# A change to a kernel

A Trainium2 kernel in raw Bass. Each change is traced through the code before it is run; then its result is given, and at the end why.

## The inputs

The reference program's inputs, by name, type and shape:

~~~text
x: float32 [64, 128, 128]
ctx_1024: float32 [64, 77, 128]
L0_attn_w_in: float32 [128, 128]
L0_attn_b_in: float32 [128]
L0_attn_conv_w: float32 [128, 128, 3]
L0_attn_conv_b: float32 [128]
L0_attn_A_log: float32 [128, 16]
L0_attn_D: float32 [128]
L0_attn_w_B: float32 [16, 128]
L0_attn_b_B: float32 [16]
L0_attn_w_C: float32 [16, 128]
L0_attn_b_C: float32 [16]
L0_attn_w_d1: float32 [8, 128]
L0_attn_b_d1: float32 [8]
L0_attn_w_d2: float32 [128, 8]
L0_attn_b_d2: float32 [128]
L0_attn_w_out: float32 [128, 128]
L0_attn_b_out: float32 [128]
L0_xattn_Wq: float32 [1024, 128]
L0_xattn_bq: float32 [1024]
L0_xattn_Wkv: float32 [2048, 128]
L0_xattn_bkv: float32 [2048]
L0_xattn_Wo: float32 [128, 1024]
L0_xattn_bo: float32 [128]
L0_ffn_w1: float32 [128, 512]
L0_ffn_b1: float32 [512]
L0_ffn_w2: float32 [512, 128]
L0_ffn_b2: float32 [128]
L1_attn_g1: float32 [128]
L1_attn_Wq: float32 [1024, 128]
L1_attn_Wkv: float32 [128, 128]
L1_attn_Wout: float32 [128, 1024]
L1_attn_g2: float32 [128]
L1_xattn_Wq: float32 [128, 128]
L1_xattn_bq: float32 [128]
L1_xattn_Wk: float32 [128, 128]
L1_xattn_bk: float32 [128]
L1_xattn_Wv: float32 [128, 128]
L1_xattn_bv: float32 [128]
L1_ffn_w1_w: float32 [512, 128]
L1_ffn_w1_s: float32 [512]
L1_ffn_w2_w: float32 [512, 128]
L1_ffn_w2_s: float32 [512]
L1_ffn_h1_w: float32 [512, 512]
L1_ffn_h1_s: float32 [512]
L1_ffn_h2_w: float32 [512, 512]
L1_ffn_h2_s: float32 [512]
L1_ffn_w3_w: float32 [128, 512]
L1_ffn_w3_s: float32 [128]
~~~

## The kernel

This version passes the check below. Parts that the changes do not touch are left out, as marked.

~~~python
from contextlib import ExitStack
import numpy as np
import concourse.bass as bass
from concourse import mybir
F32 = mybir.dt.float32
BF16 = mybir.dt.bfloat16
ALU = mybir.AluOpType
ACT = mybir.ActivationFunctionType
AX = mybir.AxisListType.X
BATCH, SEQ, C, CTX = 64, 128, 128, 77
TOK, CTOK = BATCH * SEQ, BATCH * CTX
EPS = 1e-5
STATES, RANK = 16, 8
HEADS, DH = 16, 64
PAIRS = HEADS // 2
# ... lines 16 to 22 left out
    def step(self, name):
        assert self.steps[self.turn] == name, (self.steps[self.turn], name)
        self.turn = (self.turn + 1) % len(self.steps)
        return self.sem, 1
    def at(self, name, r):
        return self.sem, len(self.steps) * r + self.steps.index(name) + 1
def begun(r):
    return not isinstance(r, int) or r >= 0
def at_columns(eng, first, n):
    return bass.ds(first if isinstance(first, int) else eng.snap(first), n)
def wait_all(eng, *marks):
    marks = [(sem, v if isinstance(v, int) else eng.snap(v)) for sem, v in marks]
    for sem, v in marks:
        eng.wait_ge(sem, v)
def drive(eng, groups, step):
    step(-1, 1, True, False, False)
    step(0, 0, True, True, False)
    step(1, 1, True, True, True)
    with eng.Fori(2, groups - 3, 2) as g:
        step(g, 0, True, True, True)
        step(g + 1, 1, True, True, True)
    step(groups - 2, 0, True, True, True)
    step(groups - 1, 1, False, True, True)
    step(groups, 0, False, False, True)
def ssm_phase(nc, S, W):
    NB = 4
    G = BATCH // NB
    N = NB * SEQ
    SLOTS = STATES
    xres = S["x"]
    with ExitStack() as ctx:
        def sb(name, shape, dt=F32):
            return ctx.enter_context(nc.sbuf_tensor("a_" + name, shape, dt))
        def ps(name, shape=(128, 512), dt=F32):
            return ctx.enter_context(nc.psum_tensor("a_" + name, list(shape), dt))
        def tr(name, steps):
            return Track(nc, ctx, "a_" + name, steps)
        xf = sb("xf", [128, 2, N])
        xt = sb("xt", [128, 2, N])
        xo = sb("xo", [128, 2, N])
# ... lines 63 to 82 left out
        t1 = sb("t1", [128, N])
        t2 = sb("t2", [128, N])
        t3 = sb("t3", [128, N])
        pb = [ps("pb0"), ps("pb1")]
        pc = [ps("pc0"), ps("pc1")]
        py = ps("py")
# ... lines 89 to 91 left out
        load = ctx.enter_context(nc.semaphore("a_load"))
# ... lines 93 to 95 left out
        vf = tr("vf", "sum sub ssum norm csum csub cssum cz clip silu gate relu delta")
        sf = tr("sf", "sq lnv rstd h conv csq clnv crstd e1 ln1 sg1 e2 ln2 sg2 bc hi absz ez lz mid")
        pef = tr("pef", "mean var h conv bc z")
# ... lines 99 to 113 left out
        def unit(g, p, k, lag, main, tail):
            if k >= lag:
                return (g, p, k - lag, SLOTS * g + k - lag) if main else None
            return (g - 1, 1 - p, k - lag + SLOTS, SLOTS * g + k - lag) if tail else None
# ... lines 118 to 414 left out
                            V.tensor_reduce(small[:, 0, :], b4(xf[:, 1 - p, :]), AX, ALU.add).then_inc(*vf.step("sum"))
# ... lines 416 to 436 left out
        def ps(name):
            return ctx.enter_context(nc.psum_tensor("p_" + name, [128, 512], F32))
# ... lines 439 to 443 left out
        made = Track(nc, ctx, "p_made", "wo ao xv f3")
# ... lines 445 to 447 left out
            def _(sp):
                sp.wait_ge(S["background"], 32)
# ... lines 450 to 470 left out
                V.tensor_scalar(cs3[:], S["center"], W["s3"], None, ALU.mult).then_inc(*vmade.step("cs3"))
# ... lines 472 to 484 left out
def cross_phase(nc, S, W):
    NB = 2
    G = BATCH // NB
    N = NB * SEQ
    NC = NB * CTX
    QH = 4
    SLOTS = NB * HEADS // QH
    xres = S["x"]
    with ExitStack() as ctx:
        def sb(name, shape, dt=F32):
            return ctx.enter_context(nc.sbuf_tensor("b_" + name, shape, dt))
        def ps(name):
            return ctx.enter_context(nc.psum_tensor("b_" + name, [128, 512], F32))
        def tr(name, steps):
            return Track(nc, ctx, "b_" + name, steps)
        xf = sb("xf", [128, 2, N])
        cf = sb("cf", [128, 2, NC])
        xt = sb("xt", [128, 2, N])
        xo = sb("xo", [128, 2, N])
        qt = sb("qt", [128, 2, PAIRS, N])
        kt = sb("kt", [128, 2, PAIRS, NB, 2, CTX])
        vv = sb("vv", [CTX, 2, NB, HEADS * DH])
        peak = sb("peak", [128, 4, QH])
        total = sb("total", [128, 4, QH])
        inv = sb("inv", [128, 4, QH])
        e = sb("e", [128, 4, QH * CTX])
        pn = sb("pn", [128, 2, QH * CTX])
        pt_sb = sb("pt_sb", [CTX, 2, QH * SEQ])
        attn = sb("attn", [128, 2, PAIRS, N])
        t2 = sb("t2", [128, N])
        t3 = sb("t3", [128, N])
        pscore = [ps("pscore0"), ps("pscore1")]
        ptr = [ps("ptr0"), ps("ptr1")]
        pattn = ps("pattn")
        pproj = [ps("pproj0"), ps("pproj1")]
        pout = ps("pout")
        load = ctx.enter_context(nc.semaphore("b_load"))
# ... lines 522 to 524 left out
        zeros = tr("zeros", "kt")
# ... lines 526 to 530 left out
        pes = tr("pes", "s")
        pet = tr("pet", "t")
        pea = tr("pea", "a")
# ... lines 534 to 539 left out
        peo = tr("peo", "out var")
        so = tr("so", "sq ln rstd")
        vo = tr("vo", "out")
# ... lines 543 to 546 left out
        def unit(g, p, k, lag, main, tail):
            if k >= lag:
                return (g, p, k - lag, SLOTS * g + k - lag) if main else None
            return (g - 1, 1 - p, k - lag + SLOTS, SLOTS * g + k - lag) if tail else None
        with nc.Block() as block:
# ... lines 552 to 578 left out
            def _(pool):
                gp = nc.gpsimd
                gp.memset(kt[:], 0.0).then_inc(*zeros.step("kt"))
                def step(g, p, front, main, tail):
                    for k in range(SLOTS):
                        if u := unit(g, p, k, 1, main, tail):
                            _, _, j, r = u
                            pool.wait_ge(*vsum.at("inv", r))
                            if begun(r - 2):
                                pool.wait_ge(*pet.at("t", r - 2))
                            gp.tensor_tensor(heads(pn[:, j % 2, :], CTX), heads(e[:, j % 4, :], CTX),
                                             over(inv[:, j % 4, :], CTX), ALU.mult).then_inc(*pnt.step("n"))
                drive(pool, G, step)
# ... lines 592 to 727 left out
            def _(dve):
                V = nc.vector
                def step(g, p, front, main, tail):
                    q = 1 - p
                    for k in range(SLOTS):
                        if u := unit(g, p, k, 4, main, tail):
                            gu, pu, j, r = u
# ... lines 735 to 746 left out
                        if u := unit(g, p, k, 0, main, tail):
                            _, _, j, r = u
                            dve.wait_ge(*pes.at("s", r))
                            scores = heads(pscore[j % 2][:, 0:QH * CTX], CTX)
# ... lines 751 to 770 left out
def gelu_phase(nc, S, W):
    NB = 4
    G = BATCH // NB
    N = NB * SEQ
# ... lines 775 to 777 left out
    with ExitStack() as ctx:
        def sb(name, shape, dt=F32):
            return ctx.enter_context(nc.sbuf_tensor("c_" + name, shape, dt))
        def ps(name):
            return ctx.enter_context(nc.psum_tensor("c_" + name, [128, 512], F32))
        def tr(name, steps):
            return Track(nc, ctx, "c_" + name, steps)
        xf = sb("xf", [128, 2, N])
        xt = sb("xt", [128, 2, N])
        xo = sb("xo", [128, 2, N])
# ... lines 788 to 795 left out
        t1 = sb("t1", [128, N])
        t2 = sb("t2", [128, N])
        t3 = sb("t3", [128, N])
# ... lines 799 to 802 left out
        load = ctx.enter_context(nc.semaphore("c_load"))
# ... lines 804 to 815 left out
        so = tr("so", "sq ln rstd")
        vo = tr("vo", "out")
# ... lines 818 to 820 left out
        peo = tr("peo", "center var")
        def unit(g, k, lag, main, tail):
            if k >= lag:
                return (g, k - lag, FC * g + k - lag) if main else None
            return (g - 1, k - lag + FC, FC * g + k - lag) if tail else None
# ... lines 826 to 837 left out
        with nc.Block() as block:
# ... lines 839 to 861 left out
            def _(pool):
                gp = nc.gpsimd
# ... lines 864 to 879 left out
            def _(pe):
                mm = nc.tensor.matmul
                def step(g, p, main, tail, late):
                    for k in range(FC):
# ... lines 884 to 898 left out
                        if u := unit(g, k, 3, main, tail):
                            gu, j, r = u
                            pu = p if k >= 3 else 1 - p
# ... lines 902 to 908 left out
            def _(act):
# ... lines 910 to 912 left out
                def step(g, p, main, tail, late):
                    for k in range(FC):
# ... lines 915 to 921 left out
                        if u := unit(g, k, 1, main, tail):
# ... lines 923 to 929 left out
                            A(gr[:, j % 2, :], left[:, j % 2, :], ACT.Gelu, bias=quarter[:]
                              ).then_inc(*knots.step("right"))
                        if late and k == 0:
                            act.wait_ge(*peo.at("center", g - 2))
                            A(t2[:], pc[:], ACT.Square).then_inc(*so.step("sq"))
                        if late and k == 2:
                            nc.scalar.preload_act_table_set("natural_log_exp_and_others")
                            act.wait_ge(*peo.at("var", g - 2))
                            A(t3[:], pv[:], ACT.Ln, bias=S["eps"]).then_inc(*so.step("ln"))
                            act.wait_ge(*so.at("ln", g - 2))
                            A(t3[:], t3[:], ACT.Exp, scale=-0.5).then_inc(*so.step("rstd"))
                            nc.scalar.preload_act_table_set("gelu_and_others")
                        if tail and k == 3:
                            act.wait_ge(*pe2.at("o", FC * g - 1))
                            A(ob[:], po[1 - p][:], ACT.Identity, bias=W["b2"]).then_inc(*sobias.step("o"))
                drive3(act, step)
            @block.vector
            def _(dve):
                V = nc.vector
                V.memset(quarter[:], 0.25).then_inc(*set_up.step("quarter"))
                def step(g, p, main, tail, late):
                    for k in range(FC):
                        if u := unit(g, k, 3, main, tail):
# ... lines 953 to 956 left out
                        if u := unit(g, k, 2, main, tail):
                            _, j, r = u
                            dve.wait_ge(*pdiff.at("d", r))
                            V.scalar_tensor_tensor(out=frac[:, j, :], in0=frac[:, j, :], scalar=4.0,
                                                   in1=gr[:, j % 2, :], op0=ALU.mult, op1=ALU.mult
                                                   ).then_inc(*vslope.step("t"))
                        if u := unit(g, k, 0, main, tail):
# ... lines 964 to 978 left out
                        if late and k == 3:
# ... lines 980 to 982 left out
                            V.tensor_tensor(xo[:, p, :], pc[:], t3[:], ALU.mult).then_inc(*vo.step("out"))
                        if tail and k == 3:
# ... lines 985 to 988 left out
                            if begun(g - 2):
                                dve.wait_ge(*peo.at("center", g - 2))
                            V.tensor_tensor(t1[:], ob[:], xt[:, 1 - p, :], ALU.add).then_inc(*vsum.step("s"))
                drive3(dve, step)
def causal_phase(nc, S, W):
# ... lines 994 to 1010 stand in the diff
        xt = sb("xt", [128, 2, N])
        xo = sb("xo", [128, 2, N])
        xn = sb("xn", [128, N])
        u2 = sb("u2", [128, N])
# ... lines 1015 to 1043 stand in the diff
        pen = tr("pen", "n")
        sqt = tr("sqt", "sq")
        vmx = tr("vmx", "max")
# ... lines 1047 to 1063 stand in the diff
                return (g + 1, 1 - p, i, PIECES * (g + 1) + i) if front else None
            i += SLOTS
            if 0 <= i < PIECES:
                return (g, p, i, PIECES * g + i) if main else None
            return None
        with nc.Block() as block:
            @block.sync
            def _(sp):
                def step(g, p, front, main, tail):
                    q = 1 - p
                    if main:
                        here = at_columns(sp, g * N, N)
                        if begun(g - 1):
                            if begun(g - 2):
                                both = [(load_t, 16 * g), vo.at("sum", g - 2)]
                                wait_all(sp, *(both if p == 0 else reversed(both)))
                            else:
                                sp.wait_ge(load_t, 16 * g)
                        sp.dma_start(xt[:, p, :], xres[:, here]).then_inc(load_t, 16)
# ... lines 1083 to 1089 stand in the diff
                    if tail:
                        back = at_columns(sp, (g - 1) * N, N)
                        sp.wait_ge(*vo.at("out", g - 1))
                        sp.dma_start(xres[:, back], xo[:, q, :]).then_inc(store, 16)
# ... lines 1094 to 1139 stand in the diff
                            if begun(r - 2):
                                pe.wait_ge(*vpt.at("unit", r - 2))
                            if i == 0:
                                op = mm(pq[k % 2][:, 0:N], W["ak"], xn[:], start=True, stop=True)
                            else:
                                for j in range(2):
                                    c = 2 * (i - 1) + j
                                    op = mm(pq[k % 2][:, N * j:N * (j + 1)], W["aq"][:, 128 * c:128 * (c + 1)], xn[:],
# ... lines 1148 to 1188 stand in the diff
                A = nc.scalar.activation
                nc.scalar.preload_act_table_set("natural_log_exp_and_others")
                act.wait_ge(*made.at("shift", 0))
# ... lines 1192 to 1219 stand in the diff
                            gu, pu, i, r = u
                            w = N if i == 0 else 2 * N
                            act.wait_ge(*pep.at("p", r))
                            if begun(r - 2):
                                act.wait_ge(*pen.at("n", r - 2))
                            A(sq[:, k % 2, 0:w], pq[k % 2][:, 0:w], ACT.Square).then_inc(*sqt.step("sq"))
                        if u := piece(g, p, k, 1, front, main):
                            gu, pu, i, r = u
                            w = N if i == 0 else 2 * N
                            act.wait_ge(*vmx.at("max", r))
                            s = ln[:, (k - 1) % 2, 0:w]
# ... lines 1231 to 1250 stand in the diff
            @block.vector
# ... lines 1252 to 1262 stand in the diff
                        if u := piece(g, p, k, 2, front, main):
# ... lines 1264 to 1274 stand in the diff
                                                ).then_inc(*vpt.step("unit"))
                        if u := piece(g, p, k, 1, front, main):
                            gu, pu, i, r = u
                            w = N if i == 0 else 2 * N
                            low = 1e-24 if i == 0 else 1e-24 / 256
# ... lines 1280 to 1310 stand in the diff
                            V.tensor_tensor(t1[:], t1[:], xt[:, q, :], ALU.add).then_inc(*vo.step("sum"))
                        if tail and k == 7:
# ... lines 1313 to 1319 stand in the diff
    G = BATCH // NB
    N = NB * SEQ
    NC = NB * CTX
    xres = S["x"]
    with ExitStack() as ctx:
        def sb(name, shape, dt=F32):
            return ctx.enter_context(nc.sbuf_tensor("e_" + name, shape, dt))
        def ps(name):
            return ctx.enter_context(nc.psum_tensor("e_" + name, [128, 512], F32))
        def tr(name, steps):
            return Track(nc, ctx, "e_" + name, steps)
        xf = sb("xf", [128, 2, N])
        cf = sb("cf", [128, 2, NC])
        xt = sb("xt", [128, 2, N])
        xo = sb("xo", [128, 2, N])
        qt = sb("qt", [128, 2, N])
        kt = sb("kt", [128, 2, NC])
        vv = sb("vv", [CTX, 3 * 2, NB * 128])
        e = sb("e", [128, NC])
        pn = sb("pn", [128, NC])
        pt_sb = sb("pt_sb", [CTX, 2, N])
        small = sb("small", [128, 3, NB])
        t2 = sb("t2", [128, N])
        t3 = sb("t3", [128, N])
        pq = ps("pq")
# ... lines 1345 to 1350 left out
        load = ctx.enter_context(nc.semaphore("e_load"))
# ... lines 1352 to 1354 left out
        pef = tr("pef", "q k v")
        sf = tr("sf", "q k")
        vf = tr("vf", "v")
        pem = tr("pem", "s t")
        vm = tr("vm", "max sub sum inv")
        sm = tr("sm", "e p")
        gm = tr("gm", "n")
        peo = tr("peo", "out var")
        so = tr("so", "sq ln rstd")
        vo = tr("vo", "out")
        def heads(ap):
            return ap.rearrange("p (b k) -> p b k", b=NB)
        def over(ap):
            return ap.unsqueeze(2).to_broadcast([128, NB, CTX])
        with nc.Block() as block:
            @block.sync
            def _(sp):
                def step(g, p, front, main, tail):
                    q = 1 - p
                    if main:
                        here = at_columns(sp, g * N, N)
                        if begun(g - 1):
                            sp.wait_ge(*peo.at("out", g - 1))
# ... lines 1378 to 1441 left out
            def _(pool):
                def step(g, p, front, main, tail):
                    if main:
                        pool.wait_ge(*vm.at("inv", g))
                        if begun(g - 1):
                            pool.wait_ge(*pem.at("t", g - 1))
                        nc.gpsimd.tensor_tensor(heads(pn[:]), heads(e[:]), over(small[:, 2, :]), ALU.mult
                                                ).then_inc(*gm.step("n"))
                drive(pool, G, step)
# ... lines 1451 to 1477 left out
            def _(dve):
                V = nc.vector
                def step(g, p, front, main, tail):
                    q = 1 - p
                    if main:
                        dve.wait_ge(*pem.at("s", g))
                        scores = heads(psc[:, 0:NC])
# ... lines 1485 to 1490 left out
                        V.tensor_reduce(small[:, 1, :], heads(e[:]), AX, ALU.add).then_inc(*vm.step("sum"))
# ... lines 1492 to 1503 left out
def ffn_phase(nc, S, W):
    NB = 4
    G = BATCH // NB
    N = NB * SEQ
    SLOTS = 2 * FC
    xres = S["x"]
    with ExitStack() as ctx:
        def sb(name, shape, dt=F32):
            return ctx.enter_context(nc.sbuf_tensor("f_" + name, shape, dt))
        def ps(name):
            return ctx.enter_context(nc.psum_tensor("f_" + name, [128, 512], F32))
        def tr(name, steps):
            return Track(nc, ctx, "f_" + name, steps)
        xf = sb("xf", [128, 2, N])
        xt = sb("xt", [128, 2, N])
        xo = sb("xo", [128, 2, N])
# ... lines 1520 to 1523 left out
        t2 = sb("t2", [128, N])
        t3 = sb("t3", [128, N])
# ... lines 1526 to 1531 left out
        load = ctx.enter_context(nc.semaphore("f_load"))
        load_t = ctx.enter_context(nc.semaphore("f_load_t"))
        store = ctx.enter_context(nc.semaphore("f_store"))
        pef = tr("pef", "ab")
        sf = tr("sf", "tanh")
        vf = tr("vf", "half prod")
        pem = tr("pem", "h")
        sm = tr("sm", "gelu")
        peo = tr("peo", "out var")
        so = tr("so", "sq ln rstd")
        vo = tr("vo", "out")
        with nc.Block() as block:
# ... lines 1544 to 1608 left out
            def _(act):
                A = nc.scalar.activation
                nc.scalar.preload_act_table_set("gelu_and_others")
                def step(g, p, front, main, tail):
                    for k in range(SLOTS):
# ... lines 1614 to 1618 left out
                        if main:
# ... lines 1620 to 1624 left out
                            dst, scale = (hb, W["t1"]) if k < FC else (hc, W["t2"])
# ... lines 1626 to 1671 left out
        made = Track(nc, ctx, "s_made", "p")
        vmade = Track(nc, ctx, "s_vmade", "sel eps bz neg wd cw cb")
        amade = Track(nc, ctx, "s_amade", "a")
        W = S["W"]
        with nc.Block() as block:
            @block.sync
            def _(sp):
                sp.dma_start(S["consts"][:], A["consts"]).then_inc(loaded, 16)
                sp.dma_start(S["wa"][:], A["wa"]).then_inc(loaded, 16)
                sp.dma_start(eye[:], A["eye"]).then_inc(loaded, 16)
                sp.dma_start(d1[:], A["w_d1"]).then_inc(loaded, 16)
                sp.dma_start(d2[:], A["w_d2"]).then_inc(loaded, 16)
                sp.dma_start(bd1[:], A["b_d1"]).then_inc(loaded, 16)
                sp.dma_start(wo[:], A["w_out"]).then_inc(loaded, 16)
                sp.dma_start(S["x"][:], A["x"]).then_inc(loaded, 16)
                sp.dma_start(S["ctx"][:], A["ctx"]).then_inc(S["background"], 16)
                sp.dma_start(S["wb"][:], A["wb"]).then_inc(S["background"], 16)
                sp.wait_ge(loaded, 128)
            @block.tensor
            def _(pe):
                pe.wait_ge(loaded, 128)
                nc.tensor.matmul(pd[:, 0:128], d1[:], d2[:], start=True, stop=True)
                nc.tensor.matmul(pd[:, 128:129], d2[:], bd1[:], start=True, stop=True)
                nc.tensor.matmul(po[:, 0:128], wo[:], S["center"][:], start=True, stop=True)
                nc.tensor.matmul(po[:, 128:129], S["center"][:], W["b_out"], start=True, stop=True
                                 ).then_inc(*made.step("p"))
            @block.scalar
            def _(act):
                act.wait_ge(loaded, 128)
                nc.scalar.activation(S["neg_a"][:], W["A_log"], ACT.Exp).then_inc(*amade.step("a"))
            @block.vector
            def _(dve):
                V = nc.vector
                dve.wait_ge(loaded, 128)
                V.tensor_copy(S["sel"][:], eye[:].unsqueeze(2).to_broadcast([96, 32, 128])).then_inc(*vmade.step("sel"))
                V.memset(S["eps_t"][:], EPS).then_inc(*vmade.step("eps"))
                dve.wait_ge(*made.at("p", 0))
                V.tensor_tensor(S["b_delta"], pd[:, 128:129], W["b_d2"], ALU.add).then_inc(*vmade.step("bz"))
                dve.wait_ge(*amade.at("a", 0))
                V.tensor_scalar(S["neg_a"][:], S["neg_a"][:], -1.0, None, ALU.mult).then_inc(*vmade.step("neg"))
                V.tensor_copy(S["w_delta"][:], pd[:, 0:128]).then_inc(*vmade.step("wd"))
                V.tensor_copy(S["cw_out"][:], po[:, 0:128]).then_inc(*vmade.step("cw"))
                V.tensor_copy(S["c_bout"], po[:, 128:129]).then_inc(*vmade.step("cb"))
                dve.wait_ge(*vmade.at("cb", 0))
# ... lines 1716 to 1720 left out
            def _(sp):
                sp.wait_ge(S["background"], 32)
                sp.dma_start(out, S["x"][:]).then_inc(stored, 16)
                sp.wait_ge(stored, 16)
# ... lines 1725 to 1734 left out
    at, out = 0, {}
# ... lines 1736 to 1740 left out
    ctx = ExitStack()
    with ctx:
        def sb(name, shape, dt=F32):
            return ctx.enter_context(nc.sbuf_tensor(name, shape, dt))
        S, W = {}, {}
# ... lines 1746 to 1748 left out
        S["ctx"] = sb("ctx", [128, CTOK])
# ... lines 1750 to 1785 left out
    I = {k: _np.asarray(v) for k, v in inputs.items()}
# ... lines 1787 to 1816 left out
    center = one - f(1 / 128)
# ... lines 1818 to 1825 left out
    given, A = {}, {}
# ... lines 1827 to 1829 left out
        A[name] = nc.dram_tensor("in_" + name, a.shape, _mybir.dt.from_np(a.dtype), kind="ExternalInput").ap()
# ... lines 1831 to 1834 left out
~~~

## The check

Each version is built for the chip and then run in the instruction-level simulator with its race detector on. The run must end, and the outputs must be finite and agree with the reference within bounds. A version can fail by a data race, a semaphore race, a deadlock, NaN or inf, wrong values, a read of memory that it has not written, or a refusal by the build. The simulator fills memory that was never written with NaN and refuses most reads of bytes that still belong to an earlier tile. The race detector takes semaphore waits and drains, with what follows from them, as order. Queue order serves between TensorE's matmuls and transposes, except in the row-tile case below; on another engine it does not order a compute instruction's write after an earlier compute instruction's read, whatever the distance. It also counts as data races, when nothing orders them, two engines on one PSUM bank and 32-partition quadrant, reads included; two matmuls from different row tiles of one tiling mode into one bank and quadrant; and two Pool instructions in which different Q7 cores both read or both write the same 16 partitions, the cores being counted from each operand's start partition. A wait on an engine's compute instruction covers its earlier compute instructions. Most reads of SBUF or PSUM bytes last written under another tensor's name are refused, padding included.

## Change 1, to the kernel above

~~~diff
--- before.py
+++ after.py
@@ -994,17 +994,18 @@
     NB = 2
     G = BATCH // NB
     N = NB * SEQ
-    QH = 4
-    SLOTS = NB * HEADS // QH
+    SLOTS = 8
+    UNITS = SLOTS // 2
+    QP = PAIRS // 2
     PIECES = 1 + PAIRS // 2
-    LAG0 = 2
+    LAG0 = 3
     SHIFT = 30
     xres = S["x"]
     with ExitStack() as ctx:
         def sb(name, shape, dt=F32):
             return ctx.enter_context(nc.sbuf_tensor("d_" + name, shape, dt))
-        def ps(name):
-            return ctx.enter_context(nc.psum_tensor("d_" + name, [128, 512], F32))
+        def ps(name, width=512):
+            return ctx.enter_context(nc.psum_tensor("d_" + name, [128, width], F32))
         def tr(name, steps):
             return Track(nc, ctx, "d_" + name, steps)
         xf = sb("xf", [128, 2, N])
@@ -1015,29 +1016,29 @@
         u3 = sb("u3", [128, N])
         sq = sb("sq", [128, 2, 2 * N])
         ln = sb("ln", [128, 2, 2 * N])
-        kn = sb("kn", [128, 2, 2, N])
+        kn = sb("kn", [128, 2, N])
         qn = sb("qn", [128, 2, PAIRS, N])
-        vx = sb("vx", [128, 2, NB, 3 * DH])
-        mask = sb("mask", [128, QH, SEQ], BF16)
-        ident = sb("ident", [128, 128], BF16)
+        vv = sb("vv", [128, 2, NB, DH])
+        ones = sb("ones", [128, DH])
+        keep = sb("keep", [128, SEQ])
         shift = sb("shift", [128, 1])
-        pr = sb("pr", [128, 2, QH * SEQ])
-        den = sb("den", [128, 2, 2 * SEQ])
+        pr = sb("pr", [128, 2, 2, QP * SEQ])
+        den = sb("den", [128, QP * SEQ])
         attn = sb("attn", [128, 2, PAIRS, N])
         t1 = sb("t1", [128, N])
         t2 = sb("t2", [128, N])
         t3 = sb("t3", [128, N])
-        pscore = [ps("pscore0"), ps("pscore1")]
+        pscore = ps("pscore", 1024)
         pattn = ps("pattn")
+        pden = ps("pden")
         pq = [ps("pq0"), ps("pq1")]
         pn = ps("pn")
-        pl = ps("pl")
-        pout = ps("pout")
+        pm = ps("pm")
         load = ctx.enter_context(nc.semaphore("d_load"))
         load_t = ctx.enter_context(nc.semaphore("d_load_t"))
         store = ctx.enter_context(nc.semaphore("d_store"))
-        made = tr("made", "ones zeros mask ident shift")
-        pef = tr("pef", "center var v")
+        made = tr("made", "ones shift full keep")
+        pef = tr("pef", "var v")
         sf = tr("sf", "sq ln rstd")
         vf = tr("vf", "xn v")
         pep = tr("pep", "p")
@@ -1047,17 +1048,18 @@
         spt = tr("spt", "ln rstd")
         vpt = tr("vpt", "unit")
         pes = tr("pes", "s")
-        ext = tr("ext", "e")
+        ext = tr("ext", "e0 e1")
+        gmt = tr("gmt", "m0 m1")
         pea = tr("pea", "a")
-        sdt = tr("sdt", "lo hi inv")
-        vat = tr("vat", "lo hi")
+        sdt = tr("sdt", "ln inv")
+        vat = tr("vat", "n")
         peo = tr("peo", "out var center var2")
         so = tr("so", "sq ln rstd sq2 ln2 rstd2")
         vo = tr("vo", "norm sum out")
-        def unit(g, p, k, lag, main, tail):
-            if k >= lag:
-                return (g, p, k - lag, SLOTS * g + k - lag) if main else None
-            return (g - 1, 1 - p, k - lag + SLOTS, SLOTS * g + k - lag) if tail else None
+        def unit(g, p, j, lag, main, tail):
+            if j >= lag:
+                return (g, p, j - lag, UNITS * g + j - lag) if main else None
+            return (g - 1, 1 - p, j - lag + UNITS, UNITS * g + j - lag) if tail else None
         def piece(g, p, k, lag, front, main):
             i = k - LAG0 - lag
             if 0 <= i < PIECES:
@@ -1083,7 +1085,7 @@
                     if front and not (isinstance(g, int) and g + 2 >= G):
                         ahead = at_columns(sp, (g + 2) * N, N)
                         if begun(g):
-                            wait_all(sp, (load, 16 * g + 32), pef.at("center", g))
+                            wait_all(sp, (load, 16 * g + 32), vf.at("xn", g))
                         else:
                             sp.wait_ge(load, 16)
                         sp.dma_start(xf[:, p, :], xres[:, ahead]).then_inc(load, 16)
@@ -1094,46 +1096,77 @@
                 sp.dma_start(xf[:, 0, :], xres[:, 0:N]).then_inc(load, 16)
                 drive(sp, G, step)
                 sp.wait_ge(store, 16 * G)
+            @block.gpsimd
+            def _(pool):
+                gp = nc.gpsimd
+                gp.memset(ones[:], 1.0).then_inc(*made.step("ones"))
+                gp.memset(shift[:], 0.5 * SHIFT * float(np.log(2.0))).then_inc(*made.step("shift"))
+                gp.memset(keep[:], 1.0).then_inc(*made.step("full"))
+                pool.wait_ge(*made.at("full", 0))
+                gp.affine_select(out=keep[:], in_=keep[:], pattern=[[1, SEQ]], compare_op=ALU.is_ge, fill=0.0, base=0,
+                                 channel_multiplier=-1).then_inc(*made.step("keep"))
+                pool.wait_ge(*made.at("keep", 0))
+                def step(g, p, front, main, tail):
+                    for j in range(UNITS):
+                        if main:
+                            r = UNITS * g + j
+                            for odd in range(2):
+                                pool.wait_ge(*ext.at(f"e{odd}", r))
+                                half = pr[:, j % 2, odd, :].rearrange("p (i t) -> p i t", i=QP)
+                                gp.tensor_tensor(half, half, keep[:].unsqueeze(1).to_broadcast([128, QP, SEQ]), ALU.mult
+                                                 ).then_inc(*gmt.step(f"m{odd}"))
+                drive(pool, G, step)
             @block.tensor
             def _(pe):
                 mm = nc.tensor.matmul
                 pe.wait_ge(*made.at("shift", 0))
+                def scores(g, p, j, r):
+                    b, hh = j // 2, j % 2
+                    if begun(r - 1):
+                        pe.wait_ge(*ext.at("e1", r - 1))
+                    pe.wait_ge(*vpt.at("unit", PIECES * g + 2 + 2 * hh))
+                    for odd in range(2):
+                        half = slice(64 * odd, 64 * odd + 64)
+                        op = mm(pscore[:, 512 * odd:512 * (odd + 1)].rearrange("p (i t) -> p i t", i=QP),
+                                kn[half, p, SEQ * b:SEQ * (b + 1)],
+                                qn[half, p, QP * hh:QP * (hh + 1), SEQ * b:SEQ * (b + 1)], start=True, stop=True)
+                    op.then_inc(*pes.step("s"))
+                def weighted(g, p, j, r):
+                    b = j // 2
+                    pe.wait_ge(*gmt.at("m1", r))
+                    if begun(r - 1):
+                        pe.wait_ge(*vat.at("n", r - 1))
+                    if j == 0:
+                        pe.wait_ge(*vf.at("v", g))
+                    for bank, w in ((pattn, vv[:, p, b, :]), (pden, ones[:])):
+                        for odd in range(2):
+                            op = mm(bank[64 * odd:64 * odd + 64, :], w, pr[:, j % 2, odd, :], start=True, stop=True,
+                                    skip_group_check=True)
+                    op.then_inc(*pea.step("a"))
                 def step(g, p, front, main, tail):
                     q = 1 - p
                     for k in range(SLOTS):
+                        if k % 2 == 0:
+                            if u := unit(g, p, k // 2, 0, main, tail):
+                                scores(*u)
+                            if u := unit(g, p, k // 2, 1, main, tail):
+                                weighted(*u)
                         if u := piece(g, p, k, 1, front, main):
                             gu, pu, i, r = u
                             pe.wait_ge(*sqt.at("sq", r))
-                            if begun(r - 1):
+                            if i == 0:
+                                pe.wait_ge(*vf.at("v", gu))
+                            else:
                                 pe.wait_ge(*vmx.at("max", r - 1))
                             w = N if i == 0 else 2 * N
                             mm(pn[:, 0:w], S["pair"], sq[:, (k - 1) % 2, 0:w], start=True, stop=True
                                ).then_inc(*pen.step("n"))
-                        if front and k == 0:
-                            pe.wait_ge(load, 16 * g + 32)
-                            if begun(g):
-                                pe.wait_ge(*vf.at("v", g))
-                            mm(pl[:, 0:N], S["center"], xf[:, q, :], start=True, stop=True).then_inc(*pef.step("center"))
-                        if u := unit(g, p, k, 2, main, tail):
-                            gu, pu, j, r = u
-                            b = j // 4
-                            pe.wait_ge(*ext.at("e", r))
-                            if begun(r - 1):
-                                pe.wait_ge(*vat.at("hi", r - 1))
-                            if j == 0:
-                                pe.wait_ge(*vf.at("v", gu))
-                            for odd in range(2):
-                                w = vx[:, pu, b, DH:3 * DH] if odd == 0 else vx[:, pu, b, 0:2 * DH]
-                                half = slice(2 * SEQ * odd, 2 * SEQ * (odd + 1))
-                                op = mm(pattn[:, half], w, pr[:, j % 2, half], start=True, stop=True)
-                            op.then_inc(*pea.step("a"))
-                        if tail and k == 6:
-                            pe.wait_ge(*vo.at("sum", g - 1))
-                            mm(pout[:, 0:N], S["center"], t1[:], start=True, stop=True).then_inc(*peo.step("center"))
-                        if tail and k == 7:
-                            pe.wait_ge(*so.at("sq2", g - 1))
-                            mm(pout[:, N:2 * N], S["mean"], t2[:], start=True, stop=True).then_inc(*peo.step("var2"))
-                        if front and k == 2:
+                        if front and k == 1:
+                            pe.wait_ge(*sf.at("sq", g + 1))
+                            if begun(g - 2):
+                                pe.wait_ge(*vo.at("out", g - 2))
+                            mm(pm[:, N:2 * N], S["mean"], u2[:], start=True, stop=True).then_inc(*pef.step("var"))
+                        if front and k == 3:
                             pe.wait_ge(*vf.at("xn", g + 1))
                         if u := piece(g, p, k, 0, front, main):
                             gu, pu, i, r = u
@@ -1148,41 +1181,34 @@
                                             start=True, stop=True)
                             op.then_inc(*pep.step("p"))
                         if front and k == 3:
+                            if begun(g):
+                                pe.wait_ge(*vmx.at("max", PIECES * (g + 1) - 1))
                             for b in range(NB):
-                                op = mm(pl[:, DH * b:DH * (b + 1)], xn[:, SEQ * b:SEQ * (b + 1)], W["av"],
-                                        start=True, stop=True)
+                                op = mm(pn[:, DH * b:DH * (b + 1)], xn[:, SEQ * b:SEQ * (b + 1)], W["av"],
+                                        start=True, stop=True, skip_group_check=True)
                             op.then_inc(*pef.step("v"))
-                        if u := unit(g, p, k, 0, main, tail):
-                            gu, pu, j, r = u
-                            b, c = j // 4, j % 4
-                            if begun(r - 2):
-                                pe.wait_ge(*ext.at("e", r - 2))
-                            pe.wait_ge(*vpt.at("unit", PIECES * gu + 1 + c))
-                            bank = pscore[j % 2]
-                            mm(bank[:], ident[:], mask[:].rearrange("p h t -> p (h t)"), start=True, stop=False,
-                               skip_group_check=True)
-                            for odd in range(2):
-                                op = mm(bank[:, 2 * SEQ * odd:2 * SEQ * (odd + 1)].rearrange("p (i t) -> p i t", i=2),
-                                        kn[:, pu, odd, SEQ * b:SEQ * (b + 1)],
-                                        qn[:, pu, 2 * c:2 * c + 2, SEQ * b:SEQ * (b + 1)],
-                                        start=False, stop=True, skip_group_check=True)
-                            op.then_inc(*pes.step("s"))
-                        if front and k == 0:
-                            pe.wait_ge(*sf.at("sq", g + 1))
-                            mm(pl[:, N:2 * N], S["mean"], u2[:], start=True, stop=True).then_inc(*pef.step("var"))
-                        if tail and 2 <= k <= 3:
-                            if k == 2:
-                                pe.wait_ge(*vat.at("hi", SLOTS * g - 1))
-                                if begun(g - 2):
-                                    pe.wait_ge(*vo.at("out", g - 2))
-                            for i in range(4 * k - 8, 4 * k - 4):
-                                op = mm(pout[:, 0:N], W["ao"][:, 128 * i:128 * (i + 1)], attn[:, q, i, :],
-                                        start=i == 0, stop=i == PAIRS - 1)
-                            if k == 3:
-                                op.then_inc(*peo.step("out"))
+                        if tail and k == 2:
+                            pe.wait_ge(*vat.at("n", UNITS * g - 1))
+                            if front:
+                                pe.wait_ge(*sf.at("ln", g + 1))
+                            elif begun(g - 2):
+                                pe.wait_ge(*vo.at("out", g - 2))
+                            for i in range(PAIRS):
+                                op = mm(pm[:, 0:N], W["ao"][:, 128 * i:128 * (i + 1)], attn[:, q, i, :],
+                                        start=i == 0, stop=i == PAIRS - 1, skip_group_check=True)
+                            op.then_inc(*peo.step("out"))
                         if tail and k == 4:
                             pe.wait_ge(*so.at("sq", g - 1))
-                            mm(pout[:, N:2 * N], S["mean"], t2[:], start=True, stop=True).then_inc(*peo.step("var"))
+                            mm(pm[:, N:2 * N], S["mean"], t2[:], start=True, stop=True, skip_group_check=True
+                               ).then_inc(*peo.step("var"))
+                        if tail and k == 6:
+                            pe.wait_ge(*vo.at("sum", g - 1))
+                            mm(pm[:, 0:N], S["center"], t1[:], start=True, stop=True, skip_group_check=True
+                               ).then_inc(*peo.step("center"))
+                        if tail and k == 7:
+                            pe.wait_ge(*so.at("sq2", g - 1))
+                            mm(pm[:, N:2 * N], S["mean"], t2[:], start=True, stop=True, skip_group_check=True
+                               ).then_inc(*peo.step("var2"))
                 drive(pe, G, step)
             @block.scalar
             def _(act):
@@ -1192,28 +1218,31 @@
                 def step(g, p, front, main, tail):
                     q = 1 - p
                     for k in range(SLOTS):
-                        if u := unit(g, p, k, 1, main, tail):
-                            _, _, j, r = u
-                            act.wait_ge(*pes.at("s", r))
-                            if begun(r - 2):
-                                act.wait_ge(*pea.at("a", r - 2))
-                            A(pr[:, j % 2, :], pscore[j % 2][:], ACT.Exp, scale=16.0).then_inc(*ext.step("e"))
-                        if u := unit(g, p, k, 2, main, tail):
-                            _, _, j, r = u
-                            act.wait_ge(*pea.at("a", r))
-                            if begun(r - 2):
-                                act.wait_ge(*vat.at("hi", r - 2))
-                            d = den[:, j % 2, :]
-                            A(d[0:64, :], pattn[64:128, 0:2 * SEQ], ACT.Ln).then_inc(*sdt.step("lo"))
-                            A(d[64:128, :], pattn[0:64, 2 * SEQ:4 * SEQ], ACT.Ln).then_inc(*sdt.step("hi"))
-                            act.wait_ge(*sdt.at("hi", r))
-                            A(d, d, ACT.Exp, scale=-1.0).then_inc(*sdt.step("inv"))
                         if front and k == 0:
-                            act.wait_ge(*pef.at("center", g + 1))
-                            A(u2[:], pl[:, 0:N], ACT.Square).then_inc(*sf.step("sq"))
+                            act.wait_ge(load, 16 * g + 32)
+                            if begun(g):
+                                act.wait_ge(*pef.at("var", g))
+                            A(u2[:], xf[:, q, :], ACT.Square).then_inc(*sf.step("sq"))
+                        if k % 2 == 0:
+                            if u := unit(g, p, k // 2, 0, main, tail):
+                                _, _, j, r = u
+                                act.wait_ge(*pes.at("s", r))
+                                if begun(r - 2):
+                                    act.wait_ge(*pea.at("a", r - 2))
+                                for odd in range(2):
+                                    A(pr[:, j % 2, odd, :], pscore[:, 512 * odd:512 * (odd + 1)], ACT.Exp, scale=16.0
+                                      ).then_inc(*ext.step(f"e{odd}"))
+                            if u := unit(g, p, k // 2, 1, main, tail):
+                                _, _, j, r = u
+                                act.wait_ge(*pea.at("a", r))
+                                if begun(r - 1):
+                                    act.wait_ge(*vat.at("n", r - 1))
+                                A(den[:], pden[:], ACT.Ln).then_inc(*sdt.step("ln"))
+                                act.wait_ge(*sdt.at("ln", r))
+                                A(den[:], den[:], ACT.Exp, scale=-1.0).then_inc(*sdt.step("inv"))
                         if front and k == 1:
                             act.wait_ge(*pef.at("var", g + 1))
-                            A(u3[:], pl[:, N:2 * N], ACT.Ln, bias=S["eps"]).then_inc(*sf.step("ln"))
+                            A(u3[:], pm[:, N:2 * N], ACT.Ln, bias=S["eps"]).then_inc(*sf.step("ln"))
                             act.wait_ge(*sf.at("ln", g + 1))
                             A(u3[:], u3[:], ACT.Exp, scale=-0.5).then_inc(*sf.step("rstd"))
                         if u := piece(g, p, k, 0, front, main):
@@ -1231,20 +1260,20 @@
                             A(s, s, ACT.Ln, scale=float(2 ** SHIFT)).then_inc(*spt.step("ln"))
                             act.wait_ge(*spt.at("ln", r))
                             A(s, s, ACT.Exp, scale=-0.5, bias=shift[:]).then_inc(*spt.step("rstd"))
+                        if tail and k == 3:
+                            act.wait_ge(*peo.at("out", g - 1))
+                            A(t2[:], pm[:, 0:N], ACT.Square).then_inc(*so.step("sq"))
                         if tail and k == 5:
                             act.wait_ge(*peo.at("var", g - 1))
-                            A(t3[:], pout[:, N:2 * N], ACT.Ln, bias=S["eps"]).then_inc(*so.step("ln"))
+                            A(t3[:], pm[:, N:2 * N], ACT.Ln, bias=S["eps"]).then_inc(*so.step("ln"))
                             act.wait_ge(*so.at("ln", g - 1))
                             A(t3[:], t3[:], ACT.Exp, scale=-0.5).then_inc(*so.step("rstd"))
-                        if tail and k == 3:
-                            act.wait_ge(*peo.at("out", g - 1))
-                            A(t2[:], pout[:, 0:N], ACT.Square).then_inc(*so.step("sq"))
                         if tail and k == 6:
                             act.wait_ge(*peo.at("center", g - 1))
-                            A(t2[:], pout[:, 0:N], ACT.Square).then_inc(*so.step("sq2"))
+                            A(t2[:], pm[:, 0:N], ACT.Square).then_inc(*so.step("sq2"))
                         if tail and k == 7:
                             act.wait_ge(*peo.at("var2", g - 1))
-                            A(t3[:], pout[:, N:2 * N], ACT.Ln, bias=S["eps"]).then_inc(*so.step("ln2"))
+                            A(t3[:], pm[:, N:2 * N], ACT.Ln, bias=S["eps"]).then_inc(*so.step("ln2"))
                             act.wait_ge(*so.at("ln2", g - 1))
                             A(t3[:], t3[:], ACT.Exp, scale=-0.5).then_inc(*so.step("rstd2"))
                 drive(act, G, step)
@@ -1252,11 +1281,6 @@
             def _(dve):
                 V = nc.vector
                 SC = V.scalar_tensor_tensor
-                V.memset(vx[:], 1.0).then_inc(*made.step("ones"))
-                V.memset(kn[:], 0.0).then_inc(*made.step("zeros"))
-                V.tensor_copy(mask[:], S["mask"].unsqueeze(1).to_broadcast([128, QH, SEQ])).then_inc(*made.step("mask"))
-                V.tensor_copy(ident[:], S["ident"]).then_inc(*made.step("ident"))
-                V.memset(shift[:], 0.5 * SHIFT * float(np.log(2.0))).then_inc(*made.step("shift"))
                 def step(g, p, front, main, tail):
                     q = 1 - p
                     for k in range(SLOTS):
@@ -1264,11 +1288,8 @@
                             gu, pu, i, r = u
                             dve.wait_ge(*spt.at("rstd", r))
                             if i == 0:
-                                for half in range(2):
-                                    a = 64 * half
-                                    op = V.tensor_tensor(kn[a:a + 64, pu, half, :], pq[(k - 2) % 2][a:a + 64, 0:N],
-                                                         ln[a:a + 64, (k - 2) % 2, 0:N], ALU.mult)
-                                op.then_inc(*vpt.step("unit"))
+                                V.tensor_tensor(kn[:, pu, :], pq[(k - 2) % 2][:, 0:N], ln[:, (k - 2) % 2, 0:N],
+                                                ALU.mult).then_inc(*vpt.step("unit"))
                             else:
                                 V.tensor_tensor(qn[:, pu, 2 * (i - 1):2 * i, :].rearrange("p i t -> p (i t)"),
                                                 pq[(k - 2) % 2][:], ln[:, (k - 2) % 2, :], ALU.mult
@@ -1280,31 +1301,30 @@
                             dve.wait_ge(*pen.at("n", r))
                             V.tensor_scalar(ln[:, (k - 1) % 2, 0:w], pn[:, 0:w], low, None, ALU.max
                                             ).then_inc(*vmx.step("max"))
-                        if u := unit(g, p, k, 2, main, tail):
-                            gu, pu, j, r = u
-                            b, c = j // 4, j % 4
-                            dve.wait_ge(*sdt.at("inv", r))
-                            for odd, name in enumerate(("lo", "hi")):
-                                a = 64 * odd
-                                V.tensor_tensor(attn[a:a + 64, pu, 2 * c:2 * c + 2, SEQ * b:SEQ * (b + 1)],
-                                                pattn[a:a + 64, 2 * SEQ * odd:2 * SEQ * (odd + 1)].rearrange("p (i t) -> p i t", i=2),
-                                                den[a:a + 64, j % 2, :].rearrange("p (i t) -> p i t", i=2), ALU.mult
-                                                ).then_inc(*vat.step(name))
-                        if front and k == 1:
+                        if front and k == 2:
                             dve.wait_ge(*sf.at("rstd", g + 1))
                             if begun(g):
                                 dve.wait_ge(*pep.at("p", PIECES * (g + 1) - 1))
-                            SC(out=xn[:], in0=pl[:, 0:N], scalar=W["g1"], in1=u3[:], op0=ALU.mult, op1=ALU.mult
+                            SC(out=xn[:], in0=xf[:, q, :], scalar=W["g1"], in1=u3[:], op0=ALU.mult, op1=ALU.mult
                                ).then_inc(*vf.step("xn"))
-                        if front and k == 4:
+                        if k % 2 == 1:
+                            if u := unit(g, p, k // 2, 1, main, tail):
+                                gu, pu, j, r = u
+                                b, hh = j // 2, j % 2
+                                dve.wait_ge(*sdt.at("inv", r))
+                                V.tensor_tensor(attn[:, pu, QP * hh:QP * (hh + 1), SEQ * b:SEQ * (b + 1)],
+                                                pattn[:].rearrange("p (i t) -> p i t", i=QP),
+                                                den[:].rearrange("p (i t) -> p i t", i=QP), ALU.mult
+                                                ).then_inc(*vat.step("n"))
+                        if front and k == 3:
                             dve.wait_ge(*pef.at("v", g + 1))
                             if begun(g - 1):
-                                dve.wait_ge(*pea.at("a", SLOTS * g - 1))
-                            V.tensor_copy(vx[:, q, :, DH:2 * DH], pl[:, 0:NB * DH].rearrange("p (b d) -> p b d", b=NB)
+                                dve.wait_ge(*pea.at("a", UNITS * g - 1))
+                            V.tensor_copy(vv[:, q, :, :], pn[:, 0:NB * DH].rearrange("p (b d) -> p b d", b=NB)
                                           ).then_inc(*vf.step("v"))
                         if tail and k == 5:
                             dve.wait_ge(*so.at("rstd", g - 1))
-                            SC(out=t1[:], in0=pout[:, 0:N], scalar=W["g2"], in1=t3[:], op0=ALU.mult, op1=ALU.mult
+                            SC(out=t1[:], in0=pm[:, 0:N], scalar=W["g2"], in1=t3[:], op0=ALU.mult, op1=ALU.mult
                                ).then_inc(*vo.step("norm"))
                             dve.wait_ge(*vo.at("norm", g - 1))
                             dve.wait_ge(load_t, 16 * g)
@@ -1313,7 +1333,7 @@
                             dve.wait_ge(*so.at("rstd2", g - 1))
                             if begun(g - 2):
                                 dve.wait_ge(store, 16 * g - 16)
-                            V.tensor_tensor(xo[:, q, :], pout[:, 0:N], t3[:], ALU.mult).then_inc(*vo.step("out"))
+                            V.tensor_tensor(xo[:, q, :], pm[:, 0:N], t3[:], ALU.mult).then_inc(*vo.step("out"))
                 drive(dve, G, step)
 def single_phase(nc, S, W):
     NB = 4
~~~

### Trace

1. The hunks, all in `causal_phase`.
- Constants: `SLOTS = 8`, `UNITS = 4`, `QP = 4`, `LAG0 = 3`; `ps` takes a width.
- Buffers: `kn` loses its zero half; `vv`, `ones`, `keep` are new; `pr`, `den` reshaped; PSUM `pscore` (1024), `pattn`, `pden`, `pq`, `pn`, `pm`; `pef` loses "center".
- Tracks `ext`, `gmt`, `sdt`, `vat`; `unit` counts in `UNITS`.
- SP: the `xf` reload waits on `vf "xn"`.
- New Pool block: constants, and the mask multiplied into `pr`.
- PE: `scores`, `weighted`; the center matmul on `xf` is removed; variance into `pm[:, N:2N]` at k = 1.
- PE: V into `pn` at k = 3; the tail into `pm` at k = 2, 4, 6, 7.
- ACT: Square of `xf`; Exp per half; Ln and Exp of `pden`.
- ACT tail reads `pm`.
- DVE: memsets removed; `kn` in one op; `xn` from `xf`; `attn` at odd k; `vv` copy at k = 3; tail from `pm`.

2. Space. PSUM banks: 2 + 1 + 1 + 2 + 1 + 1 = 8, exactly the 8 there are. SBUF: `pr` grows 4 KiB; `kn`, `vx`, `mask` and `ident` give back more than `vv`, `ones` and `keep` take. It fits.

3. Pieces. With `LAG0 = 3`, lag L puts piece i of group g+1 at k = 3 + L + i; overflow lands in the next step at k = i + L − 5. Lag 0: k = 3..7. Lag 1: i = 4 at k = 0. Lag 2: i = 3, 4 at k = 0, 1. Slots: written `pq[k % 2]` and `sq[:, k % 2]`, read `sq` at `(k - 1) % 2` and `pq` at `(k - 2) % 2`; piece 4 written at k = 7 (slot 1), read at k = 0 as (−1) % 2 = 1 and at k = 1 as (−1) % 2 = 1. Parities agree.

4. Deadlock at the step boundary? Step 0, PE k = 0: `scores` j = 0 waits unit r = 2, made by DVE in step −1 at k = 7. k = 2: j = 1 waits unit 4, made by DVE at k = 1 after ACT rstd(4) at k = 0. On ACT that rstd follows Exp for j = 0 (needs `pes` at k = 0, issued), then `vmx(4)`, from `pen(4)`, which PE issues at k = 0 after `scores` and `weighted`. ACT's `pea` wait at k = 0 is also met before it. The `pef` order is var (k = 1), v (k = 3); `vf` is xn (k = 2), v (k = 3); `so` is sq, ln, rstd, sq2, ln2, rstd2 at k = 3, 5, 6, 7. PE k = 4 waits `vf v`, from DVE k = 3, which needs only `pef v` and `pea` at k = 0. No cycle appears.

5. `pm`, one bank shared by front and tail. PE var(g+1) at k = 1 waits `vo.at("out", g - 2)`, the last DVE read of the previous step, which itself waited `so rstd2`, so ACT's ln2 read is covered. At g = 0, 1 `begun(g - 2)` is false and no tail has used `pm`; the earlier Ln read `sf ln(g)` precedes `sf sq(g+1)` on ACT, which PE waits on. PE out at k = 2 waits `sf ln(g+1)`. Var at k = 4 waits `so sq`; DVE norm waits `so rstd`; center waits `vo sum`; var2 waits `sq2`. In step G (not front) `vo out(g-2)` covers it; in step G−1 likewise. The eight-matmul group has `start=i == 0` and nothing else enters the bank in between. Ordered throughout.

6. `pn`, now also holding V. V(g+1) write waits `vmx max` of r = 5(g+1) − 1, the last read. DVE copy waits `pef v`. The next write, piece 0, waits `vf.at("v", gu)`. The two V matmuls each have `start=True` on disjoint columns and do not accumulate. Closed by those three waits.

7. `pscore` and row tiles. Odd 0 (rows 0–63) writes columns 0–511, odd 1 (rows 64–127) columns 512–1023: different banks, each always from the same row tile. The Trainium skill, PSUM — Partial Sum Buffer, says different row tiles must not share a bank at once; here they do not. Rewrite waits `ext e1(r-1)`. `pattn` and `pden` are written by column tiles on disjoint quadrants; rewrite waits `vat n(r-1)`, which followed `sdt inv`, hence the Ln of `pden`.

8. `pr`, `den`, `vv`, `attn`. ACT write of `pr` slot j % 2 waits `pea(r-2)`, which waited `gmt m1(r-2)`. Pool waits `e0`/`e1`; all its operands start at partition 0 with 128 partitions, and `keep` is waited on. `den` rewrite waits `vat n(r-1)`. `vv[q]` rewrite waits `pea(4g − 1)`. `attn[pu]` of group g is rewritten after `sdt inv`, hence after `pea(r)`, a later PE instruction than out(g−2). `kn[pu]` and `qn[pu]` rewrite follows `pen`, issued after the scores of g−1. `ones` precedes `shift` in the `made` count. Whether `affine_select` builds with these arguments the Trainium skill does not say. `u3` rewrite: `pef var(g+1)` is a PE instruction after the PE wait on `vf xn(g)`. Nothing is open here.

9. `xf`. The reload of slot p waits `vf xn(g)`, which follows `sf rstd(g)` and so ACT's Square. ACT waits `load` at 16g + 32 before reading; DVE inherits that. In step −1 ACT waits `load ≥ 16` while SP, after its own wait on 16, issues the next load, as PE did before. The order holds.

10. Values of `xn`. Before: `mm(pl[:, 0:N], S["center"], xf[:, q, :])`, with `center = one - f(1 / 128)`, then Square, mean, and `xn = pl * g1 * u3`: a layer norm over channels. After: `A(u2[:], xf[:, q, :], ACT.Square)` and `in0=xf[:, q, :]`: no mean is subtracted. Is `xf` already zero-mean over channels? `xf` loads `xres`, which `gelu_phase` writes from `V.tensor_tensor(xo[:, p, :], pc[:], t3[:], ALU.mult)`. There `pc` is read after `peo.at("center", ...)`, squared into `t2`, and `t3` is its rstd, one value per column after the mean matmul. A centered column times a per-column factor, with no gain or bias on that line, keeps mean zero. Centering is then the identity up to fp32 rounding. The matmul that fills `pc` and the call order of the phases are left out; the printed order puts `gelu_phase` directly before.

11. The mask. Before it was added ahead of Exp; now Exp runs unmasked and `keep` multiplies after. Can Exp overflow? `kn` is unit length per 64-row half; `qn` likewise with `low = 1e-24 / 256`, so the raw score is bounded by normalisation, and times 16 it stays far below the fp32 exp limit unless the left-out `S["pair"]` scales it up; unmasked entries had the same bound before. `keep`: t − partition ≥ 0 keeps key ≤ query, causal, diagonal included, so `pden` > 0. Layout: head 2·(4hh + i) + odd lands on partitions 64·odd, pair 4hh + i, as `attn` expects; `ones` gives the denominator on the same partitions.

12. Forecast. No unordered access, cycle or unwritten read was found. The riskiest new access is PE's write of `pm[:, N:2 * N]` at k = 1, closed by `pe.wait_ge(*vo.at("out", g - 2))`. The removed centering is harmless by the `xo = pc * t3` line. A residual risk lies in the builder's handling of the new Pool instruction and in the Ln range. The version should pass.

Verdict before the run: it passes the check (chance of passing: 70 in 100).

### Result

The version passed the check. It also gave the right result on a Trainium2 chip.

## Why change 1 passed

A near version failed with a data race:

~~~text
PsumBankConflict: PSUM bank conflict (core 0): Activation READ(d_pm) and the earlier DVE READ(d_pm) both use PSUM bank 7, partitions 0-31, and nothing orders them: the earlier instruction is DVE instruction #2642 and engine Activation is only synchronized with DVE instructions through #2640.
Prior Instruction I-10781 : DVE TensorCopy wait:S[d_pea]>=4 out=[dt.float32@d_vv_set:[[256, 128], [1, 128]]] in=[dt.float32@d_pm_set+256:[[512, 128], [1, 128]]]  update:S[d_vf]++1
Current Instruction I-10137 : ACT Activation wait:S[d_peo]>=1 out=[dt.float32@d_t2_set:[[256, 128], [1, 256]]] in=[dt.float32@d_pm_set:[[512, 128], [1, 256]], 0, 1, 0] func=ActivationFunctionType.Square  update:S[d_so]++1
~~~

From that version to this one (the hunks that bear on the fault; 7 others are left out):

~~~diff
--- before.py
+++ after.py
@@ -1154,17 +1155,17 @@
                             gu, pu, i, r = u
                             pe.wait_ge(*sqt.at("sq", r))
-                            if begun(r - 1):
+                            if i == 0:
+                                pe.wait_ge(*vf.at("v", gu))
+                            else:
                                 pe.wait_ge(*vmx.at("max", r - 1))
                             w = N if i == 0 else 2 * N
                             mm(pn[:, 0:w], S["pair"], sq[:, (k - 1) % 2, 0:w], start=True, stop=True
                                ).then_inc(*pen.step("n"))
-                        if front and k == 0:
+                        if front and k == 1:
                             pe.wait_ge(*sf.at("sq", g + 1))
                             if begun(g - 2):
-                                pe.wait_ge(*so.at("ln2", g - 2))
-                            if begun(g):
-                                pe.wait_ge(*vf.at("v", g))
+                                pe.wait_ge(*vo.at("out", g - 2))
                             mm(pm[:, N:2 * N], S["mean"], u2[:], start=True, stop=True).then_inc(*pef.step("var"))
-                        if front and k == 2:
+                        if front and k == 3:
                             pe.wait_ge(*vf.at("xn", g + 1))
                         if u := piece(g, p, k, 0, front, main):
@@ -1180,12 +1181,16 @@
                                             start=True, stop=True)
                             op.then_inc(*pep.step("p"))
-                        if front and k == 2:
+                        if front and k == 3:
+                            if begun(g):
+                                pe.wait_ge(*vmx.at("max", PIECES * (g + 1) - 1))
                             for b in range(NB):
-                                op = mm(pm[:, N + DH * b:N + DH * (b + 1)], xn[:, SEQ * b:SEQ * (b + 1)], W["av"],
+                                op = mm(pn[:, DH * b:DH * (b + 1)], xn[:, SEQ * b:SEQ * (b + 1)], W["av"],
                                         start=True, stop=True, skip_group_check=True)
                             op.then_inc(*pef.step("v"))
                         if tail and k == 2:
                             pe.wait_ge(*vat.at("n", UNITS * g - 1))
-                            if begun(g - 2):
+                            if front:
+                                pe.wait_ge(*sf.at("ln", g + 1))
+                            elif begun(g - 2):
                                 pe.wait_ge(*vo.at("out", g - 2))
                             for i in range(PAIRS):
@@ -1318,5 +1321,5 @@
                             if begun(g - 1):
                                 dve.wait_ge(*pea.at("a", UNITS * g - 1))
-                            V.tensor_copy(vv[:, q, :, :], pm[:, N:N + NB * DH].rearrange("p (b d) -> p b d", b=NB)
+                            V.tensor_copy(vv[:, q, :, :], pn[:, 0:NB * DH].rearrange("p (b d) -> p b d", b=NB)
                                           ).then_inc(*vf.step("v"))
                         if tail and k == 5:
~~~

The tight place is PSUM bank sharing. The rule stands in the message and in the Trainium skill, PSUM — Partial Sum Buffer: two engines on one bank and quadrant collide, reads against reads included, even at disjoint columns.

The near version staged V in `pm[:, N + DH * b:N + DH * (b + 1)]`. At k = 3 DVE copied it out: I-10781, `d_pm_set+256`, `d_pea>=4`, which is `pea.at("a", UNITS * g - 1)` at g = 1, r = 3. In the same step, ACT squared `pm[:, 0:N]`: I-10137, `d_peo>=1`, which is "out" of group 0, in the first step with a tail. ACT waited only on PE's "out", and nothing before "out" waited on that copy.

This version writes V to `pn[:, DH * b:DH * (b + 1)]` and copies from `pn[:, 0:NB * DH]`. Only PE and DVE use `pn` in the printed lines, in a chain: `vmx.at("max", PIECES * (g + 1) - 1)` before the V matmuls, `pef.at("v", g + 1)` before the copy, and `vf.at("v", gu)` before piece 0 overwrites it.

On `pm`, DVE keeps "norm" and "out", behind `so.at("rstd", g - 1)` and `so.at("rstd2", g - 1)`. ACT's next reads follow PE writes that waited on `vo`. The ACT Square also stands here, with no unordered DVE read beside it. The near version on a chip: not run.

The trace in hindsight. Steps 5 and 6 decided it, chaining accesses to `pm` and `pn`. Step 4 is false in "needs only `pef v` and `pea` at k = 0": the copy also sits behind `dve.wait_ge(*sdt.at("inv", r))` at k = 3, r = 4g, which needs `pea` from PE at k = 2. That precedes k = 4, so there is still no cycle. Steps 10 and 11 rested on left-out lines: the matmul filling `pc`, the phase order and `S["pair"]`. The result settles those doubts for these inputs, along with the `affine_select` build and the Ln range. Step 12 ranked the k = 1 write riskiest; the near version failed on where V was staged.

To carry over. When a change merges PSUM tensors into one bank, list every ACT and DVE read of that bank per slot and find a wait chain between each pair on different engines; disjoint columns and a shared producer do not order two readers.
